# A change to a kernel

A Trainium2 kernel in raw Bass. Each change is traced through the code before it is run; then its result is given, and at the end why.

## The inputs

From the reference program:

~~~python
kernel_name = 'mk_decoder_postln_d1_seqx_r8_43f6bc'
~~~

The reference program's inputs, by name, type and shape:

~~~text
x: float32 [8, 56, 256]
ctx_2048: float32 [8, 1500, 256]
itok_BxS_0_1023: int32 [8, 56]
L0_attn_Wqkv: float32 [768, 256]
L0_attn_Wproj: float32 [256, 256]
L0_xattn_W_kvc: float32 [256, 64]
L0_xattn_W_dq: float32 [256, 96]
L0_xattn_W_uq: float32 [96, 2048]
L0_xattn_W_qr: float32 [96, 1024]
L0_xattn_W_uk: float32 [64, 2048]
L0_xattn_W_kr: float32 [64, 64]
L0_xattn_W_uv: float32 [64, 2048]
L0_xattn_W_o: float32 [2048, 256]
L0_ffn_w1: float32 [1024, 256]
L0_ffn_g1: float32 [256]
L0_ffn_w2: float32 [1024, 256]
L0_ffn_g2: float32 [256]
L0_ffn_w3: float32 [256, 1024]
L0_ffn_g3: float32 [1024]
~~~

## The kernel

This version passes the check below. Parts that the changes do not touch are left out, as marked.

~~~python
from contextlib import ExitStack
import numpy as np
import concourse.bass as bass
from concourse import mybir
ALU = mybir.AluOpType
ACT = mybir.ActivationFunctionType
AXX = mybir.AxisListType.X
F32 = mybir.dt.float32
BF16 = mybir.dt.bfloat16
I32 = mybir.dt.int32
P = 128
B, S, E = 8, 56, 256
N = B * S
EC = E // P
SP = 64
RT, R = 4, 2 * S
NH, HD = 16, 16
HH = NH // 2
NG = RT * 2
VW = 2 * HD + 2
XH, XD, XC, XQ, XR = 16, 128, 64, 96, 64
XP = XH // 2
BH, HN = B // 2, N // 2
QI = 12
LK, LOOKBACK = 1500, 8
WIN = 128
KT, NKT = 125, 12
F = 1024
NEG = -1e30
MAGIC = 12582912.0
LN_EPS, RMS_EPS = 1e-5, 1e-8
C_ID, C_QC, C_QS, C_KC, C_KS, C_IO, C_CB = 0, 128, 184, 240, 368, 496, 624
C_END = C_CB + S
HMASK = C_END
C_ALL = HMASK + HH
# ... lines 36 to 54 left out
def decoder(nc, x, ctx_kv, seg, wqkv, wproj, w_kvc, w_dq, w_uq, w_qr, w_uk, w_kr, w_uv, w_o,
            w1, g1, w2, g2, w3, g3, const, kcos, ksin, kiota, out):
    with ExitStack() as stack:
        def sb(name, shape, dt=F32):
            return stack.enter_context(nc.sbuf_tensor(name, shape, dt))
        def sem(name):
            return stack.enter_context(nc.semaphore(name))
        bank = [stack.enter_context(nc.psum_tensor(f"bank{i}", [P, 512], F32)) for i in range(8)]
# ... lines 63 to 69 left out
        def carve(block, sizes):
            at, pieces = 0, {}
            for name, cols in sizes:
                pieces[name] = block[:, at:at + cols]
                at += cols
            return pieces
        lower = sb("lower", [P, 13696])
        A = carve(lower, [("wqkv_n", 6 * E), ("wproj_n", EC * E), ("xt", EC * B * SP), ("wqkv_t", EC * 3 * E), ("kt", EC * B * SP),
# ... lines 78 to 92 left out
        C = carve(lower, [("wt", 8 * E), ("x1t", EC * N), ("qct", N), ("t2", 4 * N), ("xprob", 3 * 4 * WIN), ("xpt", 2 * 4 * R), ("ctxt", XP * N)])
# ... lines 94 to 156 left out
        wtot = sb("wtot", [P, 3])
        wmean = sb("wmean", [P, 3])
        weps = sb("weps", [P, 3])
        winv = sb("winv", [P, 3])
        wone = sb("wone", [P, 2, 3])
# ... lines 162 to 164 left out
        D = carve(stage, [("junk", F), ("th", F), ("hg", 2 * F), ("hraw", 2 * F),
# ... lines 166 to 182 left out
        s_vp, s_v, s_sc, s_sub, s_exp, s_ptp, s_pt = (sem(n) for n in ("s_vp", "s_v", "s_sc", "s_sub", "s_exp", "s_ptp", "s_pt"))
        s_av, s_attn, s_atp, s_at, s_y, s_res, s_ln = (sem(n) for n in ("s_av", "s_attn", "s_atp", "s_at", "s_y", "s_res", "s_ln"))
        s_var, s_rstd = ([sem(f"{n}{i}") for i in range(3)] for n in ("s_var", "s_rstd"))
        s_up, s_ue = sem("s_up"), sem("s_ue")
        s_wabs, s_winv, s_wtanh, s_wrnd, s_watan, s_wln = (sem(n) for n in ("s_wabs", "s_winv", "s_wtanh", "s_wrnd", "s_watan", "s_wln"))
# ... lines 188 to 217 left out
        def _(sp):
            def load(dst, src, s, **kw):
                sp.dma_start(dst, src, **kw).then_inc(s, 16)
# ... lines 221 to 237 left out
            load(wo_n, w_o.rearrange("(h d) e -> d h e", d=XD), s_wo)
            sp.wait_ge(s_ue, 8)
            load(wn[0][:, :, :], w1.rearrange("(o p) e -> p o e", p=P), s_w[0])
            load(wn[1][:, :, :], w2.rearrange("(o p) e -> p o e", p=P), s_w[1])
            sp.wait_ge(s_ue, 16)
            load(wn[2][:, :, :], w3.rearrange("(o p) e -> p o e", p=P), s_w[2])
            load(g12[:, 0, :], g1.rearrange("(o e) -> o e", o=1).broadcast_to([R, E]), s_g)
# ... lines 245 to 249 left out
            with sp.If(outside > 0):
                sp.wait_ge(s_ue, UNITS)
                sp.wait_ge(s_qf, XP)
                sp.wait_ge(s_krope, 1)
# ... lines 254 to 264 left out
            for s in s_out:
                sp.wait_ge(s, 16 * RT // 2)
        @block.tensor
        def _(pe):
            mm = nc.tensor.matmul
            def turn(dst, src, eye):
                return nc.tensor.transpose(dst, src, eye)
            def turn4(dst, blocks, eye):
                for i, src in enumerate(blocks):
                    n = src.shape[0]
                    last = turn(dst[0:src.shape[1], i * n:(i + 1) * n], src, eye[0:n, 0:n])
                return last
            def turn8(dst, blocks):
                for i, src in enumerate(blocks):
                    last = turn(dst[:, i * P:(i + 1) * P], src, identb[:, :])
                return last
            def unit(u):
                o = bank[unit_bank(u)]
                if u < 2:
                    pe.wait_ge(s_v, 16)
                elif u == 23:
                    pe.wait_ge(s_sub, NG)
                else:
                    pe.wait_ge(s_ue, u - 1)
                if u < 4:
                    if u == 0:
                        pe.wait_ge(s_uq, 16)
                    last = turn4(o, [uq_n[:, (4 * u + i) * XD:(4 * u + i + 1) * XD] for i in range(4)], ident)
                elif u < 8:
                    if u == 4:
                        pe.wait_ge(s_ukuv, 32)
                    last = turn4(o, [ukuv_n[:, (4 * (u - 4) + i) * XD:(4 * (u - 4) + i + 1) * XD] for i in range(4)], ident)
                elif u < 10:
                    if u == 8:
                        pe.wait_ge(s_ue, 8)
                    for i in range(8):
                        h = 8 * (u - 8) + i
# ... lines 302 to 306 left out
                elif u == 11:
                    pe.wait_ge(s_ue, 11)
                    for c in range(EC):
                        last = mm(o[:, c * P:(c + 1) * P], wkvct[:, c * P:(c + 1) * P],
# ... lines 311 to 315 left out
                elif u < 18:
                    if u == 16:
                        pe.wait_ge(s_ue, 16)
                    h = u - 16
                    for c in range(EC):
# ... lines 321 to 364 left out
            def scores(g):
                t, hf = g // 2, g % 2
                o = bank[6 + g % 2]
                if g == 0:
                    pe.wait_ge(s_qk, 4)
                    pe.wait_ge(s_idb, 4)
                if g < 2:
                    pe.wait_ge(s_kblk, g + 1)
                else:
                    pe.wait_ge(s_sub, g - 1)
                mm(o[:, 0:HH * S], identq[:, :], causal[:, :].unsqueeze(1).broadcast_to([SP, HH, S]), start=True, stop=False)
                for a in range(2):
                    last = mm(o[a * SP:(a + 1) * SP, 0:HH * S], qt[:, hf, 2 * t + a, :], kblk[:, t, hf, a, :, :].rearrange("p h s -> p (h s)"), start=False, stop=True)
                last.then_inc(s_sc, 1)
            def prob_turn(g):
                pe.wait_ge(s_exp, g + 1)
                if g >= 2:
                    pe.wait_ge(s_pt, g - 1)
                turn4(bank[g % 2], [prob[:, g % 2, 2 * i:2 * i + 2, :].rearrange("p h s -> p (h s)") for i in range(4)], ident).then_inc(s_ptp, 1)
            def values(g):
                t, hf = g // 2, g % 2
                pe.wait_ge(s_pt, g + 1)
                if g == 0:
                    pe.wait_ge(s_v, 16)
                if hf == 0 and t >= 1:
                    pe.wait_ge(s_attn, t)
                for i in range(4):
                    for a in range(2):
                        last = mm(bank[2][a * SP:(a + 1) * SP, (4 * hf + i) * VW:(4 * hf + i + 1) * VW], probt[:, g % 2, i, a * SP:(a + 1) * SP],
                                  vblk[:, 2 * t + a, 4 * hf + i, :], start=True, stop=True)
                last.then_inc(s_av, 1)
            def attn_turn(t):
                pe.wait_ge(s_attn, t + 1)
                for c in range(EC):
                    last = turn(bank[3][:, c * P:(c + 1) * P], attn[:, t % 2, c * HH:(c + 1) * HH, :].rearrange("p h d -> p (h d)"), ident)
                last.then_inc(s_atp, 1)
            def project(t):
                pe.wait_ge(s_at, t + 1)
                if t >= 1:
                    pe.wait_ge(s_res, t)
                for c in range(EC):
                    last = mm(bank[3][0:R, E:2 * E], attnt[:, c, t * R:(t + 1) * R], wproj_t[:, c, :], start=(c == 0), stop=(c == EC - 1))
                last.then_inc(s_y, 1)
            def latent(f, x_bank, q_bank):
                for t in (2 * f, 2 * f + 1):
                    pe.wait_ge(s_ln, t + 1)
                    for c in range(EC):
                        last = turn(x_bank[:, c * HN + (t - 2 * f) * R:c * HN + (t - 2 * f + 1) * R], x1[:, t, c * P:(c + 1) * P], ident[0:R, 0:R])
                last.then_inc(s_x1tp, 1)
                pe.wait_ge(s_x1t, f + 1)
                pe.wait_ge(s_wdq, 16)
                for c in range(EC):
                    last = mm(q_bank[0:XQ, 0:HN], wdq_n[:, c, :], x1t[:, f, c, :], start=(c == 0), stop=(c == EC - 1))
                last.then_inc(s_qcp, 1)
            def query(i):
                f, pp, kind = i // QI, i % QI // 3, i % 3
                if i % QI == 0:
                    pe.wait_ge(s_qc, f + 1)
                    pe.wait_ge(s_qr, 2)
                if i == QI + 2:
                    pe.wait_ge(s_ue, UNITS)
                back = 2 if i < QI + 2 else 4 if i >= QI + 4 else 0
                if back and i >= 2:
                    pe.wait_ge(s_qi, i - back + 1)
                o = bank[query_bank(i)]
                for j in range(2):
                    if kind == 0:
                        w = wqs[:, 4 * pp + 2 * j:4 * pp + 2 * j + 2, :].rearrange("q h r -> q (h r)")
                    else:
                        w = wqa[:, 4 * pp + 2 * (kind - 1) + j, :]
                    last = mm(o[:, j * HN:(j + 1) * HN], w, qct[:, f * HN:(f + 1) * HN], start=True, stop=True)
                last.then_inc(s_qp, 1)
            scores(0)
            for g in range(NG + 3):
                if g + 1 < NG:
                    scores(g + 1)
                if g < NG:
                    mid = max(SPREAD[g], SPREAD[g + 1] - 1)
                    for u in range(SPREAD[g], mid):
                        unit(u)
                    prob_turn(g)
                    for u in range(mid, SPREAD[g + 1]):
                        unit(u)
                if 0 <= g - 1 < NG:
                    values(g - 1)
                if g >= 4 and g % 2 == 0:
                    project((g - 4) // 2)
                if g >= 3 and g % 2 == 1:
                    attn_turn((g - 3) // 2)
                if g == QSTART:
                    pe.wait_ge(s_ue, 23)
                    latent(0, bank[4], bank[5])
                    unit(23)
                if g >= QSTART:
                    for i in range(QSPREAD[g - QSTART], QSPREAD[g - QSTART + 1]):
                        query(i)
                for h in FFN_HALVES.get(g, ()):
                    unit(24 + h)
            pe.wait_ge(s_pt, NG)
            latent(1, bank[0], bank[1])
            for i in range(QI, 2 * QI):
                query(i)
            def context_out(t, downs):
                pe.wait_ge(s_xo, 2 * t + 2)
                if downs:
                    pe.wait_ge(s_r3, downs)
                if t >= 1:
                    pe.wait_ge(s_xres, t)
                for p in range(XP):
                    last = mm(bank[7][0:R, 0:E], ctxt[:, p, t * R:(t + 1) * R], wvo[:, p, :], start=(p == 0), stop=(p == XP - 1))
                last.then_inc(s_xy, 1)
            def turn_x(t, turned):
# ... lines 477 to 479 left out
                if t == 0:
                    pe.wait_ge(s_ue, UNITS)
                else:
                    pe.wait_ge(s_xqt, t)
# ... lines 484 to 489 left out
            def up(t, hf):
                k = 2 * t + hf
                if hf == 0:
                    pe.wait_ge(s_xqt, t + 1)
                if k >= 1:
                    pe.wait_ge(s_h, k)
                for g in range(2):
                    for c in range(EC):
                        last = mm(bank[1 + 2 * g][0:R, :], xqt[:, t % 2, g, c, :], wt[g][:, c, hf * 512:(hf + 1) * 512], start=(c == 0), stop=(c == EC - 1))
                last.then_inc(s_uv, 1)
            def turn_h(t, turned):
                pe.wait_ge(s_xqt, turned)
                pe.wait_ge(s_hq, t + 1)
                ob = bank[6][:, :].bitcast(BF16)
                for a in range(2):
                    if 2 * t + a >= 1:
                        pe.wait_ge(s_hqt, 2 * t + a)
                    for k in range(4):
                        last = turn(ob[:, (4 + k) * R:(5 + k) * R], hq[:, t % 2, (4 * a + k) * P:(4 * a + k + 1) * P], identb[0:R, 0:R])
                    last.then_inc(s_hqp, 1)
            def down(t, outs):
                pe.wait_ge(s_xres, outs)
                pe.wait_ge(s_hqt, 2 * t + 2)
                if t >= 1:
                    pe.wait_ge(s_r3, t)
                for k in range(8):
                    last = mm(bank[7][0:R, E:2 * E], hqt[:, k, :], wt[2][:, k, :], start=(k == 0), stop=(k == 7))
                last.then_inc(s_y3, 1)
            pe.wait_ge(s_flag, 1)
            outside = pe.value_load(flag[0:1, 0:1])
            with pe.If(outside > 0):
                pe.wait_ge(s_qi, 2 * QI)
                pe.wait_ge(s_ue, UNITS)
                with pe.Fori(0, B) as b:
                    with pe.Fori(0, NKT) as t:
# ... lines 525 to 576 left out
                def xturn(k):
                    pe.wait_ge(s_xnorm, k + 1)
                    if k >= 1:
                        pe.wait_ge(s_xpt, k)
                    for i in range(4):
                        last = turn(bank[0][:, i * R:(i + 1) * R], xprob[:, k % 3, i, :], ident[0:R, 0:R])
                    last.then_inc(s_xptp, 1)
                def xvalues(k):
                    b, hf = k // 2, k % 2
                    pe.wait_ge(s_xpt, k + 1)
                    if hf == 0 and b >= 1:
                        pe.wait_ge(s_xo, b)
                    for a in range(2):
                        last = mm(bank[2][a * XC:(a + 1) * XC, hf * 4 * S:(hf + 1) * 4 * S], vx[:, b, :], xpt[:, k % 2, :, a * S:(a + 1) * S], start=True, stop=True)
                    last.then_inc(s_xop, 1)
# ... lines 592 to 611 left out
        def _(act):
            def copy(dst, src, scale=1.0):
                return nc.scalar.activation(dst, src, ACT.Copy, scale=scale)
            def unit(u):
                o = bank[unit_bank(u)]
                act.wait_ge(s_up, u + 1)
                if u < 4:
                    last = copy(uq_t[:, 4 * u:4 * u + 4, :].rearrange("p h k -> p (h k)"), o[:, 0:4 * XQ])
                elif u < 8:
                    last = copy(ukuv_t[:, 4 * (u - 4):4 * (u - 4) + 4, :].rearrange("p h k -> p (h k)"), o[:, :])
                elif u < 10:
                    last = copy(wqa[:, 8 * (u - 8):8 * (u - 8) + 8, 0:XC], o[0:XQ, :].rearrange("p (h k) -> p h k", h=8))
                elif u == 10:
                    last = copy(wkvct[:, :], o[0:XC, 0:E])
                elif u == 11:
                    ob = o[:, 0:E].rearrange("p (c k) -> p c k", c=EC)
                    copy(wk1[:, :, XC:P], ob[:, :, 0:XR])
                    last = copy(wk2[:, :, XC:P], ob[:, :, XR:2 * XR])
                elif u < 16:
                    last = copy(kv_t[:, :, :, :].rearrange("p c b k -> p (c b k)")[:, 512 * (u - 12):512 * (u - 11)], o[:, :])
                elif u < 18:
                    if u == 16:
                        act.wait_ge(s_qr, 2)
                    h = 4 * (u - 16)
                    copy(ka[:, h:h + 4, :].rearrange("p b k -> p (b k)"), o[:, :])
                    copy(kb[XC:XC + XR // 2, h:h + 4, :].rearrange("p b k -> p (b k)"), o[XC + XR // 2:P, :])
                    last = copy(kb[XC + XR // 2:P, h:h + 4, :].rearrange("p b k -> p (b k)"), o[XC:XC + XR // 2, :])
                elif u == 18:
                    last = copy(vx[:, :, :].rearrange("p b k -> p (b k)"), o[:, :])
                elif u < 23:
                    act.wait_ge(s_flag, 1)
                    last = copy(wvo[:, 2 * (u - 19):2 * (u - 19) + 2, :].rearrange("p h e -> p (h e)"), o[:, :])
                elif u == 23:
                    last = copy(wtot[:, :], o[:, 0:3])
                else:
                    j, h = (u - 24) // 2, (u - 24) % 2
                    ob = o[:, :].bitcast(BF16)
                    if j < 2:
                        last = copy(wt[j][:, :, h * 512:(h + 1) * 512], ob.rearrange("p (c f) -> p c f", c=EC))
                    else:
                        last = copy(wt[2][:, :, h * P:(h + 1) * P], ob.rearrange("p (k e) -> p k e", k=8))
                last.then_inc(s_ue, 1)
            def sum_w(j):
                act.wait_ge(s_w[j], 16)
                if j:
                    act.wait_ge(s_wabs, j)
                nc.scalar.activation(junk_w, wn[j][:, :, :].rearrange("p a b -> p (a b)"), ACT.Abs, accum_out=wsum[:, j:j + 1]).then_inc(s_wabs, 1)
            def tanh_w(v):
                if v == 0:
                    act.wait_ge(s_winv, 1)
                half = wn[v // 2][:, :, :].rearrange("p a b -> p (a b)")[:, v % 2 * F:(v % 2 + 1) * F]
                nc.scalar.activation(half, half, ACT.Tanh, scale=winv[:, v // 2:v // 2 + 1]).then_inc(s_wtanh, 1)
            for k in range(3):
                act.wait_ge(s_wtp, k + 1)
# ... lines 666 to 668 left out
            for m in range(4):
                act.wait_ge(s_qkp, m + 1)
                d = (qt, kt)[m // 2][:, m % 2, :, :].rearrange("p b s -> p (b s)")
                copy(d, bank[(6, 7, 0, 1)[m]][:, :], HD ** -0.5 if m < 2 else 1.0).then_inc(s_qk, 1)
            act.wait_ge(s_zero, 2)
            for t in range(RT):
                act.wait_ge(s_vp, t + 1)
                for a in range(2):
                    src = bank[2 + t][a * SP:a * SP + S, 0:E].rearrange("p (h q d) -> p q h d", h=HH, q=2)
                    for q in range(2):
                        copy(vblk[q * SP:q * SP + S, 2 * t + a, :, q * HD:(q + 1) * HD], src[:, q, :, :]).then_inc(s_v, 1)
            def take_latent(f, x_bank, q_bank):
                act.wait_ge(s_x1tp, f + 1)
                copy(x1t[:, f, :, :].rearrange("p c n -> p (c n)"), x_bank[:, 0:2 * HN]).then_inc(s_x1t, 1)
                act.wait_ge(s_qcp, f + 1)
                copy(qct[:, f * HN:(f + 1) * HN], q_bank[0:XQ, 0:HN]).then_inc(s_qc, 1)
            for g in range(NG):
                act.wait_ge(s_sub, g + 1)
                if g >= 2:
                    act.wait_ge(s_ptp, g - 1)
                nc.scalar.activation(prob[:, g % 2, :, 0:S], srel[:, g % 2, :, :], ACT.Exp).then_inc(s_exp, 1)
                for u in range(SPREAD[g], SPREAD[g + 1]):
                    unit(u)
                if g in (4, 5, 6):
                    sum_w(g - 4)
                if g == min(QSTART, NG - 1):
                    take_latent(0, bank[4], bank[5])
            unit(23)
            tanh_w(0)
            tanh_w(1)
            for v in range(6):
                unit(24 + v)
                if v + 2 < 6:
                    tanh_w(v + 2)
            take_latent(1, bank[0], bank[1])
            act.wait_ge(s_wln, 1)
            nc.scalar.activation(wone[:, 0, :], wone[:, 1, :], ACT.Ln).then_inc(s_watan, 1)
            nc.scalar.activation(segm[:, :], mhalf[0:1, :], ACT.Exp)
            def square_x(t):
                act.wait_ge(s_ln, RT + t + 1)
                if t >= 1:
                    act.wait_ge(s_sq, t)
                nc.scalar.activation(junk[:, 0:E], x2[:, t, :], ACT.Square, accum_out=fs[:, t, 0:1]).then_inc(s_sq, 1)
            def take_x(t):
                act.wait_ge(s_xqp, t + 1)
                if t >= 2:
                    act.wait_ge(s_uv, 2 * (t - 1))
                copy(xqt[:, t % 2, :, :, :].rearrange("p g c s -> p (g c s)"), bank[6][:, :].bitcast(BF16)[:, 0:4 * R]).then_inc(s_xqt, 1)
            def gate(k):
                act.wait_ge(s_uv, k + 1)
                act.wait_ge(s_f, k // 2 + 1)
                if k >= 2:
                    act.wait_ge(s_h, k - 1)
                nc.scalar.activation(th[:, k % 2, :], bank[1][0:R, :], ACT.Tanh, scale=fs[:, k // 2, 14:15]).then_inc(s_th, 1)
            def square_h(k):
                t, hf = k // 2, k % 2
                act.wait_ge(s_h, k + 1)
                if k:
                    act.wait_ge(s_hsq, k)
                nc.scalar.activation(junk[:, 512:1024], hraw[:, t % 2, hf * 512:(hf + 1) * 512], ACT.Square, accum_out=fs[:, t, 16 + hf:17 + hf]).then_inc(s_hsq, 1)
            def take_h(t):
                for a in range(2):
                    act.wait_ge(s_hqp, 2 * t + a + 1)
                    if t >= 1 and a == 0:
                        act.wait_ge(s_y3, t)
                    copy(hqt[:, 4 * a:4 * a + 4, :].rearrange("p k s -> p (k s)"), bank[6][:, :].bitcast(BF16)[:, 4 * R:8 * R]).then_inc(s_hqt, 1)
# ... lines 735 to 789 left out
        def _(v):
            steps = [0]
            def link(ins):
                steps[0] += 1
                ins.then_inc(s_dve, 1)
                v.wait_ge(s_dve, steps[0])
            def turned_prob(g):
                v.wait_ge(s_ptp, g + 1)
                if g >= 2:
                    v.wait_ge(s_av, g - 1)
                nc.vector.tensor_copy(probt[:, g % 2, :, :].rearrange("p h k -> p (h k)"), bank[g % 2][:, :]).then_inc(s_pt, 1)
            def row_stats(n, t, r):
                link(nc.vector.bn_stats(stats[:, :], r))
                link(nc.vector.bn_aggr(mv[:, n, t, :], stats[:, :]))
                nc.vector.tensor_scalar(veps[:, n, t:t + 1], mv[:, n, t, 1:2], LN_EPS, None, ALU.add).then_inc(s_var[n], 1)
            def normal(n, t, r, dst, done):
                v.wait_ge(s_rstd[n], t + 1)
                nc.vector.tensor_scalar(dst, r, mv[:, n, t, 0:1], rstd[:, n, t:t + 1], ALU.subtract, ALU.mult).then_inc(done, 1)
            v.wait_ge(s_zero, 3)
# ... lines 809 to 816 left out
            def soft(g):
                v.wait_ge(s_sc, g + 1)
                s = bank[6 + g % 2][:, 0:HH * S].rearrange("p (h s) -> p h s", h=HH)
                link(nc.vector.tensor_reduce(smax[:, g % 2, :], s, AXX, ALU.max))
                if g >= 2:
                    v.wait_ge(s_exp, g - 1)
                nc.vector.tensor_tensor(srel[:, g % 2, :, :], s, smax[:, g % 2, :].unsqueeze(2).broadcast_to([P, HH, S]), ALU.subtract).then_inc(s_sub, 1)
            def normalise(t):
                v.wait_ge(s_av, 2 * t + 2)
                o = bank[2][:, 0:HH * VW].rearrange("p (h w) -> p h w", h=HH)
                link(nc.vector.reciprocal(orec[:, :, :], o[:, :, 2 * HD:VW]))
                if t >= 2:
                    v.wait_ge(s_atp, t - 1)
                nc.vector.tensor_tensor(attn[:, t % 2, :, :].rearrange("p (h q) d -> p h q d", q=2), o[:, :, 0:2 * HD].rearrange("p h (q d) -> p h q d", q=2),
                                        orec[:, :, :].unsqueeze(3).broadcast_to([P, HH, 2, HD]), ALU.mult).then_inc(s_attn, 1)
            def attn_turned(t):
                v.wait_ge(s_atp, t + 1)
                nc.vector.tensor_copy(attnt[:, :, t * R:(t + 1) * R].rearrange("p c (a s) -> p c a s", a=2),
                                      bank[3][:, 0:E].rearrange("p (c a s) -> p c a s", c=EC, a=2)[:, :, :, 0:S]).then_inc(s_at, 1)
            def add1(t):
                v.wait_ge(s_y, t + 1)
                nc.vector.tensor_tensor(res[:, t % 2, :], bank[3][0:R, E:2 * E], xn[:, t, :], ALU.add).then_inc(s_res, 1)
                v.wait_ge(s_res, t + 1)
                row_stats(0, t, res[:, t % 2, :])
            def norm1(t):
                normal(0, t, res[:, t % 2, :], x1[:, t, :], s_ln)
            qcos = cst[:, C_QC:C_QC + S].unsqueeze(1).unsqueeze(1).broadcast_to([P, 2, BH, S])
            qsin = cst[:, C_QS:C_QS + S].unsqueeze(1).unsqueeze(1).broadcast_to([P, 2, BH, S])
            def query(i):
                f, pp, kind = i // QI, i % QI // 3, i % 3
                v.wait_ge(s_qp, i + 1)
                o = bank[query_bank(i)][:, 0:2 * HN].rearrange("p (j b s) -> p j b s", j=2, b=BH)
                if kind == 0:
                    n = i // 3
                    if n >= 2:
                        v.wait_ge(s_qf, n - 1)
                    for q in range(2):
                        rows = slice(q * XR, (q + 1) * XR)
                        last = nc.vector.tensor_tensor(t2[XR:P, n % 2, :, :, q, :], o[rows, :, :, :], qsin[rows, :, :, :], ALU.mult)
                else:
                    last = nc.vector.tensor_tensor(qf[:, f, 2 * pp + kind - 1, :, :, :].rearrange("p b q s -> p q b s"), o, qcos, ALU.mult)
                last.then_inc(s_qi, 1)
            def round_w(h):
                if h == 0:
                    v.wait_ge(s_krope, 1)
                if h >= 2:
                    v.wait_ge(s_up, 24 + h - 1)
                v.wait_ge(s_wtanh, h + 1)
                nc.vector.tensor_scalar(wrnd[:, h % 2, :], wn[h // 2][:, :, :].rearrange("p a b -> p (a b)")[:, h % 2 * F:(h % 2 + 1) * F],
                                        MAGIC, MAGIC, ALU.add, ALU.subtract).then_inc(s_wrnd, 1)
            soft(0)
            for g in range(NG + 3):
                if g + 1 < NG:
                    soft(g + 1)
                if g < NG:
                    turned_prob(g)
                if g >= 5 and g % 2 == 1:
                    norm1((g - 5) // 2)
                if g >= 3 and g % 2 == 1:
                    normalise((g - 3) // 2)
                if g >= 4 and g % 2 == 0:
                    add1((g - 4) // 2)
                if g >= 3 and g % 2 == 1:
                    attn_turned((g - 3) // 2)
                if g >= QSTART:
                    for i in range(QSPREAD[g - QSTART], QSPREAD[g - QSTART + 1]):
                        query(i)
                if g == 2:
                    v.wait_ge(s_seg, 48)
                    link(nc.vector.tensor_scalar(segc[:, :], segr[:, :], -(WIN - 1) / 2.0, None, ALU.add))
                    link(nc.vector.tensor_tensor(segc[:, :], segc[:, :], segc[:, :], ALU.mult))
                    link(nc.vector.tensor_reduce(segm[:, :], segc[:, :], AXX, ALU.max))
                    nc.vector.tensor_scalar(flag[:, :], segm[:, :], (WIN / 2.0) ** 2 - WIN / 4.0, None, ALU.is_gt).then_inc(s_flag, 1)
                if g == NG - 1:
                    v.wait_ge(s_ue, 24)
                    link(nc.vector.tensor_scalar(wmean[:, :], wtot[:, :], 1.0 / (F * E), None, ALU.mult))
                    link(nc.vector.tensor_scalar(weps[:, :], wmean[:, :], RMS_EPS, None, ALU.add))
                    nc.vector.reciprocal(winv[:, :], weps[:, :]).then_inc(s_winv, 1)
                    link(nc.vector.tensor_scalar(wone[:, 0, :], wmean[:, :], -1.0, 1.0, ALU.mult, ALU.add))
                    link(nc.vector.reciprocal(wone[:, 0, :], wone[:, 0, :]))
                    link(nc.vector.tensor_scalar(wone[:, 1, :], wmean[:, :], 1.0, None, ALU.add))
                    nc.vector.tensor_tensor(wone[:, 1, :], wone[:, 1, :], wone[:, 0, :], ALU.mult).then_inc(s_wln, 1)
                for h in FFN_HALVES.get(g, ()):
                    round_w(h)
            norm1(RT - 1)
            for i in range(QI, 2 * QI):
                query(i)
            def add2(t):
                v.wait_ge(s_xy, t + 1)
                nc.vector.tensor_tensor(res[:, t % 2, :], bank[7][0:R, 0:E], x1[:, t, :], ALU.add).then_inc(s_xres, 1)
                v.wait_ge(s_xres, t + 1)
                row_stats(1, t, res[:, t % 2, :])
            def norm2(t):
                normal(1, t, res[:, t % 2, :], x2[:, t, :], s_ln)
            def scale_x(t):
                f = fs[:, t, :]
                if t == 0:
                    v.wait_ge(s_g, 48)
                v.wait_ge(s_ln, RT + t + 1)
                link(nc.vector.tensor_tensor(xg[:, :, :], x2[:, t, :].unsqueeze(1).broadcast_to([R, 2, E]), g12[:, :, :], ALU.mult))
                nc.vector.tensor_reduce(f[:, 2:4], xg[:, :, :], AXX, ALU.max, apply_absolute_value=True).then_inc(s_xg, 1)
            def quant_x(t):
                f = fs[:, t, :]
# ... lines 920 to 930 left out
                if t >= 2:
                    v.wait_ge(s_xqp, t - 1)
                nc.vector.tensor_scalar(xq[:, t % 2, :, :], xg[:, :, :], MAGIC, None, ALU.subtract).then_inc(s_xq, 1)
                v.wait_ge(s_xq, t + 1)
                link(nc.vector.scalar_tensor_tensor(f[:, 10:12], f[:, 4:6], 1.0 / 127.0, watan[0:R, 0:2], ALU.mult, ALU.mult))
                nc.vector.tensor_scalar(f[:, 14:15], f[:, 10:11], 0.5, None, ALU.mult).then_inc(s_f, 1)
                link(nc.vector.scalar_tensor_tensor(f[:, 15:16], f[:, 10:11], 0.5, f[:, 11:12], ALU.mult, ALU.mult))
            def hidden(k):
                t, hf = k // 2, k % 2
                v.wait_ge(s_th, k + 1)
                if t >= 2:
                    v.wait_ge(s_hg, 2 * (t - 1))
                    v.wait_ge(s_hsq, 2 * (t - 1))
                link(nc.vector.scalar_tensor_tensor(th[:, k % 2, :], th[:, k % 2, :], 1.0, bank[1][0:R, :], ALU.add, ALU.mult))
                nc.vector.tensor_tensor(hraw[:, t % 2, hf * 512:(hf + 1) * 512], th[:, k % 2, :], bank[3][0:R, :], ALU.mult).then_inc(s_h, 1)
            def max_h(t):
                f = fs[:, t, :]
                v.wait_ge(s_hsq, 2 * t + 2)
                link(nc.vector.tensor_tensor(f[:, 19:20], f[:, 16:17], f[:, 17:18], ALU.add))
                link(nc.vector.tensor_tensor(f[:, 20:21], f[:, 15:16], f[:, 15:16], ALU.mult))
                link(nc.vector.scalar_tensor_tensor(f[:, 19:20], f[:, 19:20], 1.0 / F, f[:, 20:21], ALU.mult, ALU.mult))
                nc.vector.tensor_scalar(f[:, 21:22], f[:, 19:20], RMS_EPS, None, ALU.add).then_inc(s_ms, 1)
                v.wait_ge(s_hg, 2 * t + 2)
                link(nc.vector.tensor_reduce(f[:, 18:19], hg[:, t % 2, :], AXX, ALU.max, apply_absolute_value=True))
            def quant_h(t):
                f = fs[:, t, :]
                v.wait_ge(s_rr3, t + 1)
                link(nc.vector.tensor_tensor(f[:, 23:24], f[:, 22:23], f[:, 15:16], ALU.mult))
                link(nc.vector.tensor_scalar(f[:, 24:25], f[:, 18:19], f[:, 23:24], 1e-4, ALU.mult, ALU.max))
                link(nc.vector.reciprocal(f[:, 25:26], f[:, 24:25]))
                link(nc.vector.tensor_scalar(f[:, 26:27], f[:, 25:26], f[:, 23:24], 127.0, ALU.mult, ALU.mult))
                link(nc.vector.scalar_tensor_tensor(f[:, 27:28], f[:, 24:25], 1.0 / 127.0, watan[0:R, 2:3], ALU.mult, ALU.mult))
                link(nc.vector.tensor_scalar(hg[:, t % 2, :], hg[:, t % 2, :], f[:, 26:27], MAGIC, ALU.mult, ALU.add))
                if t >= 2:
                    v.wait_ge(s_hqp, 2 * (t - 1))
                nc.vector.tensor_scalar(hq[:, t % 2, :], hg[:, t % 2, :], MAGIC, None, ALU.subtract).then_inc(s_hq, 1)
            def add3(t):
                v.wait_ge(s_y3, t + 1)
                nc.vector.scalar_tensor_tensor(r3[:, t % 2, :], bank[7][0:R, E:2 * E], fs[:, t, 27:28], x2[:, t, :], ALU.mult, ALU.add).then_inc(s_r3, 1)
                v.wait_ge(s_r3, t + 1)
                row_stats(2, t, r3[:, t % 2, :])
            def norm3(t):
                if t >= 2:
                    v.wait_ge(s_out[t % 2], 16 * (t // 2))
                normal(2, t, r3[:, t % 2, :], yout[:, t % 2, :], s_yo)
# ... lines 976 to 1037 left out
            with v.Else():
                def xmaxima(k):
                    v.wait_ge(s_xs, k + 1)
                    if k >= 3:
                        v.wait_ge(s_xexp, k - 2)
                    nc.vector.tensor_reduce(xmax[:, k % 3, :], bank[4 + k % 2][0:R, :].rearrange("p (h k) -> p h k", h=4), AXX, ALU.max, negate=True).then_inc(s_xmax, 1)
                def xrecip(k):
                    v.wait_ge(s_xexp, k + 1)
                    if k >= 3:
                        v.wait_ge(s_xnorm, k - 2)
                    nc.vector.reciprocal(xrec[:, k % 3, :], xsum[:, k % 3, :]).then_inc(s_xrec, 1)
                def xturned(k):
                    v.wait_ge(s_xptp, k + 1)
                    if k >= 2:
                        v.wait_ge(s_xop, k - 1)
                    nc.vector.tensor_copy(xpt[:, k % 2, :, :].rearrange("p h k -> p (h k)"), bank[0][:, 0:4 * R]).then_inc(s_xpt, 1)
# ... lines 1054 to 1080 left out
        def _(g):
# ... lines 1082 to 1106 left out
                            segf[0:S, :].unsqueeze(2).broadcast_to([S, B, WIN]), ALU.subtract).then_inc(s_pool, 1)
            g.wait_ge(s_pool, 5)
            g.tensor_tensor(dist[:, :, :], dist[:, :, :], dist[:, :, :], ALU.mult).then_inc(s_pool, 1)
            g.wait_ge(s_pool, 6)
            g.tensor_scalar(xmask[:, :, :], dist[:, :, :], LOOKBACK ** 2 / 4.0, NEG, ALU.is_gt, ALU.mult).then_inc(s_mask, 1)
            def root(n, t):
                g.wait_ge(s_var[n], t + 1)
                g.tensor_tensor(rstd[:, n, t:t + 1], veps[:, n, t:t + 1], mhalf[:, :], ALU.pow).then_inc(s_rstd[n], 1)
            root(0, 0)
            root(0, 1)
            g.wait_ge(s_rstd[0], 2)
            g.wait_ge(s_ue, 18)
            kc = cst[XC:P, C_KC:C_KC + WIN].unsqueeze(1).broadcast_to([XR, B, WIN])
            ks = cst[XC:P, C_KS:C_KS + WIN].unsqueeze(1).broadcast_to([XR, B, WIN])
            g.tensor_tensor(ka[XC:P, :, :], ka[XC:P, :, :], kc, ALU.mult).then_inc(s_pool, 1)
            g.tensor_tensor(kb[XC:P, :, :], kb[XC:P, :, :], ks, ALU.mult).then_inc(s_pool, 1)
            g.wait_ge(s_pool, 8)
            g.tensor_tensor(ka[XC:P, :, :], ka[XC:P, :, :], kb[XC:P, :, :], ALU.add).then_inc(s_krope, 1)
            g.wait_ge(s_krope, 1)
            root(0, 2)
            g.wait_ge(s_rstd[0], RT - 1)
            for n in range(2 * QI // 3):
                if n == QI // 3:
                    g.wait_ge(s_qf, n)
                    root(0, 3)
                    g.wait_ge(s_rstd[0], RT)
                g.wait_ge(s_qi, 3 * n + 3)
                rope = qf[XR:P, n // 4, 2 * (n % 4):2 * (n % 4) + 2, :, :, :].rearrange("p h b q s -> p (h b q s)")
                g.tensor_tensor(rope, rope, t2[XR:P, n % 2, :, :, :, :].rearrange("p h b q s -> p (h b q s)"), ALU.add).then_inc(s_qf, 1)
            g.wait_ge(s_qf, XP)
            def rms_x(t):
                f = fs[:, t, :]
                g.wait_ge(s_sq, t + 1)
                g.tensor_scalar(f[:, 12:13], f[:, 0:1], 1.0 / E, RMS_EPS, ALU.mult, ALU.add).then_inc(s_pool, 1)
                g.wait_ge(s_pool, 9 + t)
                g.tensor_tensor(f[:, 1:2], f[:, 12:13], mhalf[:, :], ALU.pow).then_inc(s_rr, 1)
            def gain_h(k):
                t, cols = k // 2, slice((k % 2) * 512, (k % 2 + 1) * 512)
                g.wait_ge(s_h, k + 1)
                if t == 0:
                    g.wait_ge(s_g, 48)
                if t >= 2:
                    g.wait_ge(s_hq, t - 1)
                g.tensor_tensor(hg[:, t % 2, cols], hraw[:, t % 2, cols], g3b[:, cols], ALU.mult).then_inc(s_hg, 1)
            def root_h(t):
                g.wait_ge(s_ms, t + 1)
                g.tensor_tensor(fs[:, t, 22:23], fs[:, t, 21:22], mhalf[:, :], ALU.pow).then_inc(s_rr3, 1)
# ... lines 1154 to 1177 left out
                        gain_h(2 * t + 1)
                    for t in tile(k, DVE_MH):
                        root_h(t)
KS = 2 * B
PE_OUT, DVE_ADD2, DVE_NORM2, ACT_SQX, DVE_QX = 7, 8, 9, 9, 10
PE_TURN_X, ACT_XT, PE_UP0, ACT_GATE0, DVE_H0 = 11, 11, 12, 12, 13
PE_UP1, ACT_GATE1, DVE_H1, ACT_SQH, DVE_MH = 14, 14, 15, 15, 16
DVE_QH, PE_TURN_H, ACT_TAKE_H, PE_DOWN, DVE_ADD3, DVE_NORM3 = 17, 17, 17, 18, 18, 19
STEPS = DVE_NORM3 + 4 * (RT - 1) + 1
FFN_HALVES = {8: (0, 1), 9: (2, 3), 10: (4, 5)}
QSTART = 7
QSPREAD = [0, 4, 8, 12, 12]
def unit_bank(u):
    return 4 + u % 2 if u < 23 else 6 + u % 2
def query_bank(i):
    return 4 + i % 2 if i < QI else 4 + i % 4
def tile(k, first):
    t, off = divmod(k - first, 4)
    return [t] if off == 0 and 0 <= t < RT else []
def started(k, first):
    return min(RT, max(0, (k - 1 - first) // 4 + 1))
UNITS = 30
SPREAD = [0, 4, 8, 12, 16, 18, 20, 23, 23]
def kernel(x, ctx_2048, itok_BxS_0_1023, L0_attn_Wqkv, L0_attn_Wproj, L0_xattn_W_kvc, L0_xattn_W_dq, L0_xattn_W_uq,
# ... lines 1202 to 1215 left out
    for name, a in named.items():
        a = np.ascontiguousarray(a)
        arrays[f"in_{name}"] = a
        args.append(nc.dram_tensor(f"in_{name}", a.shape, mybir.dt.from_np(a.dtype), kind="ExternalInput").ap())
    args.append(nc.dram_tensor("out_y", (N, E), F32, kind="ExternalOutput").ap())
# ... lines 1221 to 1224 left out
~~~

## The check

Each version is built for the chip and then run in the instruction-level simulator with its race detector on. The run must end, and the outputs must be finite and agree with the reference within bounds. A version can fail by a data race, a semaphore race, a deadlock, NaN or inf, wrong values, a read of memory that it has not written, or a refusal by the build. The simulator fills memory that was never written with NaN and refuses most reads of bytes that still belong to an earlier tile.

## Change 1, to the kernel above

~~~diff
--- before.py
+++ after.py
@@ -284,7 +284,9 @@
                     pe.wait_ge(s_v, 16)
                 elif u == 23:
                     pe.wait_ge(s_sub, NG)
-                else:
+                elif u == 24:
+                    pe.wait_ge(s_res, RT)
+                elif u != 25:
                     pe.wait_ge(s_ue, u - 1)
                 if u < 4:
                     if u == 0:
@@ -395,6 +397,8 @@
                 last.then_inc(s_av, 1)
             def attn_turn(t):
                 pe.wait_ge(s_attn, t + 1)
+                if t >= 1:
+                    pe.wait_ge(s_res, t)
                 for c in range(EC):
                     last = turn(bank[3][:, c * P:(c + 1) * P], attn[:, t % 2, c * HH:(c + 1) * HH, :].rearrange("p h d -> p (h d)"), ident)
                 last.then_inc(s_atp, 1)
@@ -422,7 +426,7 @@
                     pe.wait_ge(s_qc, f + 1)
                     pe.wait_ge(s_qr, 2)
                 if i == QI + 2:
-                    pe.wait_ge(s_ue, UNITS)
+                    pe.wait_ge(s_ue, 24)
                 back = 2 if i < QI + 2 else 4 if i >= QI + 4 else 0
                 if back and i >= 2:
                     pe.wait_ge(s_qi, i - back + 1)
@@ -435,35 +439,36 @@
                     last = mm(o[:, j * HN:(j + 1) * HN], w, qct[:, f * HN:(f + 1) * HN], start=True, stop=True)
                 last.then_inc(s_qp, 1)
             scores(0)
-            for g in range(NG + 3):
+            for g in range(NG):
                 if g + 1 < NG:
                     scores(g + 1)
-                if g < NG:
-                    mid = max(SPREAD[g], SPREAD[g + 1] - 1)
-                    for u in range(SPREAD[g], mid):
-                        unit(u)
-                    prob_turn(g)
-                    for u in range(mid, SPREAD[g + 1]):
-                        unit(u)
-                if 0 <= g - 1 < NG:
+                mid = max(SPREAD[g], SPREAD[g + 1] - 1)
+                for u in range(SPREAD[g], mid):
+                    unit(u)
+                prob_turn(g)
+                for u in range(mid, SPREAD[g + 1]):
+                    unit(u)
+                if g >= 1:
                     values(g - 1)
                 if g >= 4 and g % 2 == 0:
                     project((g - 4) // 2)
                 if g >= 3 and g % 2 == 1:
                     attn_turn((g - 3) // 2)
-                if g == QSTART:
-                    pe.wait_ge(s_ue, 23)
-                    latent(0, bank[4], bank[5])
-                    unit(23)
-                if g >= QSTART:
-                    for i in range(QSPREAD[g - QSTART], QSPREAD[g - QSTART + 1]):
-                        query(i)
-                for h in FFN_HALVES.get(g, ()):
+            unit(23)
+            values(NG - 1)
+            pe.wait_ge(s_ue, 23)
+            latent(0, bank[4], bank[5])
+            project(RT - 2)
+            for i in range(2 * QI):
+                query(i)
+                if i == 1:
+                    attn_turn(RT - 1)
+                if i == 3:
+                    project(RT - 1)
+                if i == QI - 1:
+                    latent(1, bank[0], bank[1])
+                for h in FFN_HALVES.get(i, ()):
                     unit(24 + h)
-            pe.wait_ge(s_pt, NG)
-            latent(1, bank[0], bank[1])
-            for i in range(QI, 2 * QI):
-                query(i)
             def context_out(t, downs):
                 pe.wait_ge(s_xo, 2 * t + 2)
                 if downs:
@@ -691,16 +696,15 @@
                     unit(u)
                 if g in (4, 5, 6):
                     sum_w(g - 4)
-                if g == min(QSTART, NG - 1):
-                    take_latent(0, bank[4], bank[5])
             unit(23)
-            tanh_w(0)
-            tanh_w(1)
+            take_latent(0, bank[4], bank[5])
             for v in range(6):
-                unit(24 + v)
-                if v + 2 < 6:
-                    tanh_w(v + 2)
-            take_latent(1, bank[0], bank[1])
+                tanh_w(v)
+            for i in range(2 * QI):
+                if i == QI - 1:
+                    take_latent(1, bank[0], bank[1])
+                for h in FFN_HALVES.get(i, ()):
+                    unit(24 + h)
             act.wait_ge(s_wln, 1)
             nc.scalar.activation(wone[:, 0, :], wone[:, 1, :], ACT.Ln).then_inc(s_watan, 1)
             nc.scalar.activation(segm[:, :], mhalf[0:1, :], ACT.Exp)
@@ -865,11 +869,10 @@
                 nc.vector.tensor_scalar(wrnd[:, h % 2, :], wn[h // 2][:, :, :].rearrange("p a b -> p (a b)")[:, h % 2 * F:(h % 2 + 1) * F],
                                         MAGIC, MAGIC, ALU.add, ALU.subtract).then_inc(s_wrnd, 1)
             soft(0)
-            for g in range(NG + 3):
+            for g in range(NG):
                 if g + 1 < NG:
                     soft(g + 1)
-                if g < NG:
-                    turned_prob(g)
+                turned_prob(g)
                 if g >= 5 and g % 2 == 1:
                     norm1((g - 5) // 2)
                 if g >= 3 and g % 2 == 1:
@@ -878,29 +881,35 @@
                     add1((g - 4) // 2)
                 if g >= 3 and g % 2 == 1:
                     attn_turned((g - 3) // 2)
-                if g >= QSTART:
-                    for i in range(QSPREAD[g - QSTART], QSPREAD[g - QSTART + 1]):
-                        query(i)
                 if g == 2:
                     v.wait_ge(s_seg, 48)
                     link(nc.vector.tensor_scalar(segc[:, :], segr[:, :], -(WIN - 1) / 2.0, None, ALU.add))
                     link(nc.vector.tensor_tensor(segc[:, :], segc[:, :], segc[:, :], ALU.mult))
                     link(nc.vector.tensor_reduce(segm[:, :], segc[:, :], AXX, ALU.max))
                     nc.vector.tensor_scalar(flag[:, :], segm[:, :], (WIN / 2.0) ** 2 - WIN / 4.0, None, ALU.is_gt).then_inc(s_flag, 1)
-                if g == NG - 1:
-                    v.wait_ge(s_ue, 24)
-                    link(nc.vector.tensor_scalar(wmean[:, :], wtot[:, :], 1.0 / (F * E), None, ALU.mult))
-                    link(nc.vector.tensor_scalar(weps[:, :], wmean[:, :], RMS_EPS, None, ALU.add))
-                    nc.vector.reciprocal(winv[:, :], weps[:, :]).then_inc(s_winv, 1)
-                    link(nc.vector.tensor_scalar(wone[:, 0, :], wmean[:, :], -1.0, 1.0, ALU.mult, ALU.add))
-                    link(nc.vector.reciprocal(wone[:, 0, :], wone[:, 0, :]))
-                    link(nc.vector.tensor_scalar(wone[:, 1, :], wmean[:, :], 1.0, None, ALU.add))
-                    nc.vector.tensor_tensor(wone[:, 1, :], wone[:, 1, :], wone[:, 0, :], ALU.mult).then_inc(s_wln, 1)
-                for h in FFN_HALVES.get(g, ()):
+            v.wait_ge(s_ue, 24)
+            link(nc.vector.tensor_scalar(wmean[:, :], wtot[:, :], 1.0 / (F * E), None, ALU.mult))
+            link(nc.vector.tensor_scalar(weps[:, :], wmean[:, :], RMS_EPS, None, ALU.add))
+            nc.vector.reciprocal(winv[:, :], weps[:, :]).then_inc(s_winv, 1)
+            link(nc.vector.tensor_scalar(wone[:, 0, :], wmean[:, :], -1.0, 1.0, ALU.mult, ALU.add))
+            link(nc.vector.reciprocal(wone[:, 0, :], wone[:, 0, :]))
+            link(nc.vector.tensor_scalar(wone[:, 1, :], wmean[:, :], 1.0, None, ALU.add))
+            nc.vector.tensor_tensor(wone[:, 1, :], wone[:, 1, :], wone[:, 0, :], ALU.mult).then_inc(s_wln, 1)
+            normalise(RT - 1)
+            for i in range(2 * QI):
+                query(i)
+                if i == 0:
+                    add1(RT - 2)
+                if i == 1:
+                    attn_turned(RT - 1)
+                if i == 2:
+                    norm1(RT - 2)
+                if i == 3:
+                    add1(RT - 1)
+                if i == 6:
+                    norm1(RT - 1)
+                for h in FFN_HALVES.get(i + 1, ()):
                     round_w(h)
-            norm1(RT - 1)
-            for i in range(QI, 2 * QI):
-                query(i)
             def add2(t):
                 v.wait_ge(s_xy, t + 1)
                 nc.vector.tensor_tensor(res[:, t % 2, :], bank[7][0:R, 0:E], x1[:, t, :], ALU.add).then_inc(s_xres, 1)
@@ -1113,8 +1122,7 @@
                 g.wait_ge(s_var[n], t + 1)
                 g.tensor_tensor(rstd[:, n, t:t + 1], veps[:, n, t:t + 1], mhalf[:, :], ALU.pow).then_inc(s_rstd[n], 1)
             root(0, 0)
-            root(0, 1)
-            g.wait_ge(s_rstd[0], 2)
+            g.wait_ge(s_rstd[0], 1)
             g.wait_ge(s_ue, 18)
             kc = cst[XC:P, C_KC:C_KC + WIN].unsqueeze(1).broadcast_to([XR, B, WIN])
             ks = cst[XC:P, C_KS:C_KS + WIN].unsqueeze(1).broadcast_to([XR, B, WIN])
@@ -1123,10 +1131,11 @@
             g.wait_ge(s_pool, 8)
             g.tensor_tensor(ka[XC:P, :, :], ka[XC:P, :, :], kb[XC:P, :, :], ALU.add).then_inc(s_krope, 1)
             g.wait_ge(s_krope, 1)
+            root(0, 1)
             root(0, 2)
             g.wait_ge(s_rstd[0], RT - 1)
             for n in range(2 * QI // 3):
-                if n == QI // 3:
+                if n == 1:
                     g.wait_ge(s_qf, n)
                     root(0, 3)
                     g.wait_ge(s_rstd[0], RT)
@@ -1184,11 +1193,9 @@
 PE_UP1, ACT_GATE1, DVE_H1, ACT_SQH, DVE_MH = 14, 14, 15, 15, 16
 DVE_QH, PE_TURN_H, ACT_TAKE_H, PE_DOWN, DVE_ADD3, DVE_NORM3 = 17, 17, 17, 18, 18, 19
 STEPS = DVE_NORM3 + 4 * (RT - 1) + 1
-FFN_HALVES = {8: (0, 1), 9: (2, 3), 10: (4, 5)}
-QSTART = 7
-QSPREAD = [0, 4, 8, 12, 12]
+FFN_HALVES = {6: (0,), 8: (1,), 10: (2,), 13: (3,), 15: (4,), 17: (5,)}
 def unit_bank(u):
-    return 4 + u % 2 if u < 23 else 6 + u % 2
+    return 4 + u % 2 if u < 23 else 6 if u == 23 else 2 + u % 2
 def query_bank(i):
     return 4 + i % 2 if i < QI else 4 + i % 4
 def tile(k, first):
~~~

### Trace

1. Hunks in order.
- PE `unit`: u=24 waits `s_res>=RT`, u=25 waits nothing here, the others wait `s_ue>=u-1`.
- PE `attn_turn(t)`: adds `s_res>=t` for t>=1 (bank 3).
- PE `query`: at i=14, `s_ue>=UNITS` becomes `s_ue>=24`.
- PE main loop: runs g 0..7; then unit(23), values(7), latent 0 on banks 4/5, project(2), 24 queries with attn_turn(3), project(3), latent 1 on banks 0/1, and units 24..29 interleaved.
- ACT: take_latent(0) after unit(23), six tanh_w, then units 24..29 and take_latent(1) at i=11.
- DVE: loop cut to g 0..7; the weight statistics, normalise(3), queries, add1, norm1, round_w follow.
- Pool: root(0,1) moves after the key rope, root(0,3) to n==1.
- Constants: FFN_HALVES keyed by query; unit 23 on bank 6; units 24+ on banks 2/3.

2. Loop pieces. Attention turns: inside at g=3,5,7 give t=0,1,2; then attn_turn(3). Projects: g=4,6 give 0,1; then 2 and 3. DVE: normalise at g=3,5,7 is t=0..2, then 3; add1 0,1 inside, 2 and 3 after; norm1 at g=5,7 is 0,1, then 2,3; attn_turned 0..2, then 3. Every count is complete.

3. attn_turn's new wait. At g=5, attn_turn(1) waits `s_res>=1`. DVE add1(0) runs at g=4 after project(0), issued by PE at g=4. At g=7, attn_turn(2) waits s_res 2, from add1(1) at DVE g=6. attn_turn(3) waits s_res 3: add1(2) follows DVE query(0), while PE issued project(2) before query(0). All are reachable, and bank 3 is read by add1 before the turn writes it.

4. Does project write bank 3 while attn_turned reads it? project(t) waits `s_at>=t+1`. For project(2): DVE attn_turned(2) is at g=7, before the statistics. For project(3), attn_turned(3) is after DVE query(1), and PE runs project(3) after query 3, whose wait is s_qi>=2. That is met.

5. Bank 6 for unit 23. PE waits `s_sub>=NG`, so soft(7) and soft(6) are done with banks 6 and 7. DVE soft(7) runs at g=6, before turned_prob(6). PE's prob_turn(7) does not depend on unit 23. ACT copies bank 6 in its unit(23) after Exp(7) and units to 22. At u==23 the `s_sub` arm replaces the s_ue arm. Closed.

6. latent(0): PE waits `s_ue>=23`, which counts units 0..22, so banks 4/5 are drained. It waits s_ln 1 and 2: norm1(0) at DVE g=5 and norm1(1) at g=7. norm1(1) needs root(0,1).
Pool now does root(0,1) after `s_ue>=18` and the key rope. ACT units 0..17 end at SPREAD[5]=18, that is g=4, and units to 17 wait on PE units only. ACT's sum_w(0) at g=4 follows those units, its load released at s_ue 8. So Pool proceeds without norm1(1).
Row_stats(0,1) happens at DVE g=6. Pool's root(0,2) then waits `s_var[0]>=3`, from add1(2), after DVE query(0). Pool only starts the rope for n=0 at s_qi 3 after root(0,2).

7. Cycle search through Pool. DVE query(0) needs s_qp 1, needing s_qc 1 from take_latent(0), which ACT does after unit(23). No Pool dependence there. add1(2) then releases root(0,2). norm1(2) after query 2 needs s_rstd 3: Pool supplies it, since `s_rstd>=2` does not depend on s_qi. Pool then n=0 waits s_qi 3: query 2 is already done on DVE, before norm1(2).
At n=1 Pool waits s_qf 1, then root(0,3), which needs s_var 4 from add1(3) after DVE query 3. Query 3 has n=1, with no s_qf wait. Good.
DVE query(6) (kind 0, n=2) waits s_qf 1, met by Pool n=0. norm1(3) follows query(6) and needs s_rstd 4, which comes before the n=1 rope. Fine.

8. Could the early root(0,3) share a semaphore wait ambiguously? s_rstd[0] is raised by Pool alone; the `s_rstd[0]>=RT-1` and `>=RT` waits follow the preceding root. s_qf at n=1 is 1. The final `s_qf>=XP` is 8 of 8. Unambiguous.

9. res buffers, t%2. add1(2) writes res slot 0 after norm1(0) at g=5; add1(3) writes slot 1 after norm1(1) at g=7. Both follow on DVE, whose norm1 read had completed to give s_ln; many link waits lie between. `stats` is one buffer, written by bn_stats of the next tile after linked bn_aggr. Closed.

10. attn slot: normalise(3) waits s_atp 2 and s_av 8. PE's values(7) comes after unit(23), before latent(0). values(7) waits s_pt 8: turned_prob(7) at DVE g=7. values(6) at g=7 waits s_attn 3 only for hf 0: g=6 is t=3,hf 0, so s_attn>=3, i.e. normalise(2). DVE at g=7 does turned_prob(7), norm1(1), normalise(2). turned_prob(7) needs s_ptp 8, and PE prob_turn(7) precedes values(6) at g=7. norm1(1) needs Pool root(0,1) and s_ue 18, available. normalise(2) needs s_av 6, from values(5) at PE g=6. Good.
DVE g=7 attn_turned(2) needs PE attn_turn(2) at g=7, which needs s_attn 3. Good.
DVE then waits s_ue 24: ACT unit(23), from PE unit(23) before values(7). Good.

11. Units 24+ now use banks 2 and 3. Unit 24 (bank 2) after PE query(6): bank 2 was last written by values(7), last read by normalise(3), which DVE issues before query(0). Its wait `s_res>=RT` covers add1(3), later than normalise(3) on DVE. add1(3) is after DVE query 3; PE reaches query 6 needing s_qi 5. Unit 25 (bank 3): add1(3) and attn_turned(3) read it; PE already waited s_res 4 at unit 24. Unit 26 waits s_ue 25, unit 24's evacuation of bank 2; unit 27 waits 26. Closed.

12. round_w placement. h=0 fires at DVE i+1==6, so after query 5; PE's unit 24 after query 6. round_w(0) needs `s_krope>=1`, s_wtanh 1: tanh on ACT after take_latent(0), needing s_winv from statistics. Good.
round_w(1) after DVE 7, h=2 after DVE 9 waits s_up 25, i.e. unit 24 after PE query 6. PE query 7 waits s_qi 6, so PE is free. h=3 after DVE 12 waits s_up 26: unit 25 after PE query 8. h=4 after DVE 14 waits s_up 27: unit 26 after PE query 10. h=5 after DVE 16 waits s_up 28: unit 27 after PE query 13.
Does DVE query 14 exist before that? PE query 14 needs s_ue 24, long met. PE query 16 waits s_qi 13. Unit 28 after PE 15 needs s_wrnd 5 (round_w(4), after DVE 14) and s_ue 27. Unit 29 after PE 17 needs round_w(5), after DVE 16; PE query 16 is already issued. No cycle. The unit body for 24+ is left out; s_wrnd is the presumed wait.

13. ACT order. All six tanh_w precede unit 24, and none waits on round_w; each is in place on a separate half of wn. Units 24, 25, 26 precede take_latent(1)? FFN key 10 is i=10, before i==11, where take_latent(1) comes first, then 13.. . PE latent(1) is after query 11. Matching orders. latent(1) needs s_ln 4: norm1(3) after DVE query 6. Good. Banks 0/1: last written by prob_turn(6)/(7), read by turned_prob; PE waited s_pt 8 in values(7). Removing the explicit s_pt wait is covered.

14. Query banks after QI: i=12 bank 4, 13 bank 5, 14 bank 6, 15 bank 7. i=12 waits s_qi 11 (bank 4 last used by query 10), i=13 waits 12. i=14, back=0: bank 6 last held unit 23, evacuated at s_ue 24, now the exact wait. i=15 bank 7: soft(7) done. i=16 waits s_qi 13. Query 0 on bank 4 after latent(0): bank 4 was copied by s_x1t; query 1 on bank 5 follows s_qc 1. The bank 0/1 latent copies also close by s_x1t and s_qc.

15. Later users of banks 2/3. Outside branch waits s_ue UNITS on PE. turn_x(0) waits `s_ue>=UNITS`; up writes banks 1 and 3 after s_xqt. xvalues(0) writes bank 2: it waits only s_xpt and, for b>=1, s_xo. Bank 2's last unit is 28, evacuated at s_ue 29. PE itself, in unit 29, waited s_ue 28 only (unit 28 is the 29th copy). Question: is ACT's copy of unit 28 ordered before xvalues(0)? xvalues(0) waits s_xpt 1, DVE, from xturn(0), which needs s_xnorm 1, after s_xexp: Exp on ACT, issued after units 28, 29 on the strict-FIFO ACT queue. ACT's Exp for x comes after wln, Ln; with several later ACT instructions. FIFO starts in order, and the chain passes Exp completion. xscores lines are left out, but its Exp follows the copy on ACT in any case.

16. SBUF carve aliasing. C lies on `lower`: wt, x1t, qct, t2 share bytes with A's kt and the regions before it; the offsets past kt are left out. Units 24 to 27 write wt at C offset 0..2047, over A's wqkv_n and wproj_n, dead by then. x1t (offset 2048, 896 columns) and qct (448, ending 3392), t2 (1792, ending 5184), are written by take_latent(0) and query(0).
A: wqkv_n 1536, wproj_n 512 to 2048, xt 1024 to 3072, wqkv_t 1536 to 4608, kt 1024 to 5632. So t2 (3392..5184) overlaps wqkv_t and kt. kt feeds the key blocks kblk, built before scores. x1t overlaps xt, used at start. Scores all precede latent(0), and kblk's writers precede scores through s_kblk. attnt and wproj_t lie after kt or elsewhere; x1t, qct and t2 end at 5184, inside kt, so they miss whatever follows. xprob, at 5184 to 6720, and xpt to 7616 could cover later pieces, but those are written only after the queries, past project(3).

17. D's stage pieces (junk, th, hg) serve after the main loop; their writers still follow the last query on their engines. `res` moved reads were checked in step 9. norm1(3) writes x1 tile 3 before latent(1). sum_w runs at g=4..6 on ACT, so wsum is ready for unit 23, which also ran after the same ACT sums; the s_wabs wait sits in the left-out unit body. That unit now comes before values(7), and sum_w(2) on ACT at g=6 waits only s_w[2], released by s_ue 16. No cycle.

18. Weighing. No deadlock survives the ordered traces, all banks have an ordering wait, and no new operand form appears. The riskiest access is units 24/25 on banks 2/3, closed by `pe.wait_ge(s_res, RT)` at u==24. Next is xvalues(0) on bank 2, closed through ACT's Exp chain. Remaining uncertainty sits in the left-out unit and xscores lines. The forecast is a pass.

Verdict before the run: it passes the check (chance of passing: 77 in 100).

### Result

The version passed the check.

## Why change 1 passed

A near version failed with a data race:

~~~text
PsumBankConflict: PSUM bank conflict (core 0): DVE READ(bank3) and the earlier PE WRITE(bank3) both use PSUM bank 3, partitions 0-31, and nothing orders them: the earlier instruction is PE instruction #289 and engine DVE is only synchronized with PE instructions through #285.
Prior Instruction I-519 :  PE Matmult out=[dt.float32@bank3_set+128:[[512, 128], [1, 128]]] in=[dt.float32@cst_set:[[688, 128], [1, 128]], dt.float32@lower_set+12672:[[13696, 128], [1, 128]]] start_tensor_calc=True stop_tensor_calc=True is_transpose=True tile_size=(128, 128) tile_position=(0, 0)  update:S[s_atp]++1
[cut]
~~~

From that version to this one:

~~~diff
--- before.py
+++ after.py
@@ -398,4 +398,6 @@
             def attn_turn(t):
                 pe.wait_ge(s_attn, t + 1)
+                if t >= 1:
+                    pe.wait_ge(s_res, t)
                 for c in range(EC):
                     last = turn(bank[3][:, c * P:(c + 1) * P], attn[:, t % 2, c * HH:(c + 1) * HH, :].rearrange("p h d -> p (h d)"), ident)
~~~

The place that could break most easily is bank 3. `attn_turn` writes columns 0 to 255 and `add1` reads columns 256 to 511. By the Trainium skill's PSUM page, two engines in one bank and quadrant collide even at disjoint columns; the message applies the same bank rule.

In the kernel before the change, `pe.wait_ge(s_attn, t + 1)` was enough. DVE ran `normalise(t)` after `add1(t-1)`: `add1(2)` at g=8, `normalise(3)` at g=9. The change puts `normalise(RT - 1)` ahead of the query loop and `add1(RT - 2)` after DVE's query 0. `s_attn>=4` then no longer says that `add1(2)` has read bank 3, and PE's query 1 has no wait of its own before `attn_turn(RT - 1)`.

The near version lacks `pe.wait_ge(s_res, t)`. Its message has a DVE read of bank 3 against a transpose that updates `s_atp`. The pair is likely `attn_turn(3)` and `add1(2)`: query 0 ending at #285, two matmuls of query 1 and two transposes reach #289, and DVE is synchronized through #285. With the added line, PE waits `s_res>=3`, which `add1(2)` raises on completion. It adds no deadlock: past `normalise(3)`, which `s_attn>=4` already waits for, `add1(2)` needs only `project(2)` and query 0, both issued earlier on PE.

On a chip. No chip run of this version is shown, and a pass in the simulator leaves that open.

The trace in hindsight. The forecast was right. Step 3 decided it in part: it found the new wait reachable and the read of bank 3 placed before the turn. It did not see that `normalise(3)` now precedes `add1(2)`, so that `s_attn` alone no longer suffices; step 18 named units 24/25 as the riskiest access instead.

Step 17 is false in "waits only s_w[2]": `sum_w(2)` also waits `s_wabs>=2`. No cycle follows, since ACT raises it in `sum_w(1)`.

Step 6 is false in "wait on PE units only": ACT's `unit(16)` also waits `s_qr>=2`, a wait that the change leaves as it was. Step 7 is false in "No Pool dependence there": `s_qc` 1 comes after `latent(0)`, which waits `s_ln>=2`, and so needs `norm1(1)` and Pool's `root(0, 1)`. Step 6 had already traced that wait as reachable, so no cycle follows. In step 1, "the others" is too wide: units 0, 1 and 23 keep their own arms.

Steps 12 and 17 presumed waits in the left-out body of `unit`, step 15 leaned on left-out xscores lines, and step 16 guessed offsets past kt. The pass settles these for the simulator only.

To carry over. When a change reorders instructions on one engine, check for each semaphore wait whether it also covered an earlier read by that engine in the same PSUM bank, disjoint columns included, and whether that read still precedes the increment.
